# A change to a kernel

A Trainium2 kernel in raw Bass. Each change is traced through the code before it is run; then its result is given, and at the end why.

## The inputs

From the reference program:

~~~python
kernel_name = 'mk_decoder_postln_d2_seqx_r4_55ddc0'
~~~

The reference program's inputs, by name, type and shape:

~~~text
x: float32 [2, 1024, 256]
ctx_1024: float32 [2, 64, 256]
fside_BxSxS2_0: float32 [2, 1024, 64]
L0_attn_w_in: float32 [768, 256]
L0_attn_b_in: float32 [768]
L0_attn_conv_w: float32 [768, 3]
L0_attn_conv_b: float32 [768]
L0_attn_w1: float32 [64, 33]
L0_attn_b1: float32 [64]
L0_attn_w2: float32 [512, 64]
L0_attn_b2: float32 [512]
L0_attn_filt_bias: float32 [2, 256]
L0_attn_filt_decay: float32 [2, 256]
L0_attn_w_out: float32 [256, 256]
L0_attn_b_out: float32 [256]
L0_xattn_Wq: float32 [256, 256]
L0_xattn_bq: float32 [256]
L0_xattn_Wk: float32 [256, 256]
L0_xattn_bk: float32 [256]
L0_ffn_slot_init: float32 [64, 256]
L0_ffn_w1: float32 [512, 128]
L0_ffn_b1: float32 [128]
L0_ffn_w2: float32 [128, 64]
L0_ffn_b2: float32 [64]
L0_ffn_tau: float32 [1]
L0_ffn_Wih: float32 [768, 256]
L0_ffn_Whh: float32 [768, 256]
L0_ffn_bih: float32 [768]
L0_ffn_bhh: float32 [768]
L0_ffn_wq: float32 [256, 64]
L0_ffn_bq: float32 [64]
L0_ffn_wk: float32 [256, 64]
L0_ffn_bk: float32 [64]
L0_ffn_wv: float32 [256, 256]
L0_ffn_bv: float32 [256]
L0_ffn_ln_g: float32 [256]
L0_ffn_ln_b: float32 [256]
L0_ffn_wvp: float32 [256, 256]
L0_ffn_bvp: float32 [256]
L0_ffn_wo: float32 [256, 256]
L0_ffn_bo: float32 [256]
L1_attn_in_proj_w: float32 [768, 256]
L1_attn_in_proj_b: float32 [768]
L1_attn_out_proj_w: float32 [256, 256]
L1_attn_out_proj_b: float32 [256]
L1_xattn_Wq: float32 [256, 256]
L1_xattn_bq: float32 [256]
L1_xattn_Wk: float32 [256, 256]
L1_xattn_bk: float32 [256]
L1_xattn_Wv: float32 [256, 256]
L1_xattn_bv: float32 [256]
L1_xattn_beta_risk: float32 []
L1_xattn_beta_prio: float32 []
L1_xattn_beta_impl: float32 []
L1_ffn_gate_weight: float32 [32, 256]
L1_ffn_e_score_correction_bias: float32 [32]
L1_ffn_experts_gate_up: float32 [32, 256, 256]
L1_ffn_experts_down: float32 [32, 256, 128]
L1_ffn_shared_gate_w: float32 [256, 256]
L1_ffn_shared_up_w: float32 [256, 256]
L1_ffn_shared_down_w: float32 [256, 256]
~~~

## The kernel

This version passes the check below. Parts that the changes do not touch are left out, as marked.

~~~python
from contextlib import ExitStack
import math
import numpy as np
import concourse.bass as bass
from concourse import mybir
F32 = mybir.dt.float32
F32R = mybir.dt.float32r
ALU = mybir.AluOpType
ACT = mybir.ActivationFunctionType
AX = mybir.AxisListType
B, L, D = 2, 1024, 256
TOK = B * L
P = 128
TILES = TOK // P
UNITS = TILES // 2
# ... lines 16 to 27 left out
WARM_UPS = 2
# ... lines 29 to 46 left out
    def wait(self, value=None):
# ... lines 48 to 58 left out
def weights(nc, m, scope, tag, parts, flat=None):
# ... lines 60 to 74 left out
    w.loaded = nc.alloc_semaphore(f"{tag}_loaded") if flat is not None else new_semaphore(nc, m, f"{tag}_loaded")
    w.count = 16 * len(parts)
# ... lines 77 to 105 left out
                           ALU.mult, ALU.add).then_inc(m.w_cross.widened, 1)
def make_keys(t, m, bank):
    w, BK = m.w_cross, B * KEYS
    WkT, ctxT = buffers(w, "wkT ctxT")
    t.wait_ge(w.loaded, w.count)
    for e in range(KD):
        for k in range(KD):
            ins = t.matmul(m.PS[:, bank, e * BK:(e + 1) * BK], WkT[:, k, e * P:(e + 1) * P], ctxT[:, k, :],
                           start=k == 0, stop=k == KD - 1)
    ins.then_inc(w.keys, 1)
def copy_keys(a, m, bank):
    w, BK = m.w_cross, B * KEYS
    a.wait_ge(w.keys, 1)
    for e in range(KD):
        a.activation(w.KT[:, e, :], m.PS[:, bank, e * BK:(e + 1) * BK], ACT.Identity,
                     bias=col(m, f"x{w.layer}_bk", e)).then_inc(w.keyed, 1)
def fold_queries(t, m, bank):
    w, BK = m.w_cross, B * KEYS
    Wq, = buffers(w, "wq")
    t.wait_ge(w.keyed, KD)
    t.wait_ge(w.widened, KD)
    for k in range(KD):
        for e in range(KD):
            t.matmul(m.PS[:, bank, k * BK:(k + 1) * BK], Wq[:, e, k * P:(k + 1) * P], w.KT[:, e, :],
                     start=e == 0, stop=e == KD - 1)
    for e in range(KD):
        ins = t.matmul(m.PS[:, bank, KD * BK:(KD + 1) * BK], w.bq[:, e, :], w.KT[:, e, :], start=e == 0, stop=e == KD - 1)
    ins.then_inc(w.folded, 1)
def copy_folded(a, m, bank):
    w, BK = m.w_cross, B * KEYS
    a.wait_ge(w.folded, 1)
    a.activation(w.A[:, :, :], m.PS[:, bank, 0:(KD + 1) * BK].rearrange("p (k n) -> p k n", k=KD + 1),
                 ACT.Identity).then_inc(w.ready, 1)
def slot_weights(nc, d, m, scope):
    R = B * SLOTS
    m.w_route = weights(nc, m, scope, "sr", (
        ("w1m", [P, KD, P], chunks(d["f_w1"][D:2 * D, :])), ("w1", [P, KD, P], chunks(d["f_w1"][0:D, :])),
        ("slots", [SLOTS, D], d["slots2"][0:SLOTS, :]), ("w2", [P, SLOTS], d["f_w2"]), ("b2", [P, SLOTS], rows_of(d["f_b2"])),
        ("tau", [P, 1], rows_of(d["f_tau"]))))
    m.w_update = weights(nc, m, scope, "su", (
        ("slotsT", [P, KD, R], chunks(d["slotsT2"])), ("whh", [P, KD, 3 * D], chunks(d["f_whhT"])),
        ("wih", [P, KD, 3 * D], chunks(d["f_wihT"])), ("bih", [P, 3 * D], rows_of(d["f_bih"])),
        ("bhh", [P, 3 * D], rows_of(d["f_bhh"])), ("slots", [P, D], d["slots2"]),
        ("wq", [P, KD, 64], chunks(d["f_wq"])), ("wk", [P, KD, 64], chunks(d["f_wk"])), ("wv", [P, KD, D], chunks(d["f_wv"])),
        ("bv", [P, D], rows_of(d["f_bv"])), ("ln_g", [P, D], rows_of(d["f_ln_g"])), ("ln_b", [P, D], rows_of(d["f_ln_b"])),
        ("wvp", [P, KD, D], chunks(d["f_wvp"])), ("bvp", [P, D], rows_of(d["f_bvp"])), ("wo", [P, KD, D], chunks(d["f_wo"])),
        ("bo", [P, D], rows_of(d["f_bo"]))))
def axis_weights(nc, d, m):
    fw, iv = (x[:, :, :, :].rearrange("p c z n -> p (c z n)") for x in (m.FW, m.IV))
    m.w_axis = weights(nc, m, None, "aa", (("w", [P, KD, 3 * D], chunks(d["a_inT"])),
                                           ("bias", [P, 3 * D], rows_of(d["a_in_b"]))), flat=fw)
    m.w_axis_out = weights(nc, m, None, "ao", (("w", [P, KD, D], chunks(d["a_outT"])),
                                               ("bias", [P, D], rows_of(d["a_out_b"]))), flat=iv)
def col(m, name, j=0, rows=P):
    at = COLS[name][0] + j
    return m.cols[0:rows, at:at + 1]
def rows_of(vector, n=P):
# ... lines 163 to 171 stand in the diff
    s.mv = scope.enter_context(nc.sbuf_tensor(f"{tag}_mv", [P, UNITS, 2, 2], F32))
    s.std = scope.enter_context(nc.sbuf_tensor(f"{tag}_std", [P, UNITS, 2], F32))
    s.rstd = scope.enter_context(nc.sbuf_tensor(f"{tag}_rstd", [P, UNITS, 2], F32))
    s.shift = scope.enter_context(nc.sbuf_tensor(f"{tag}_shift", [P, UNITS, 2], F32))
    s.out_done, s.summed, s.stats, s.root, s.scaled, s.normed_first, s.normed_second, s.turned, s.xt_done = (
        new_semaphore(nc, m, f"{tag}_{n}") for n in
        ("out_done", "summed", "stats", "root", "scaled", "normed_first", "normed_second", "turned", "xt_done"))
    return s
def norm_sum(v, dve, m, s, u, bank, first=lambda: None):
    x = m.X[:, 2 * u:2 * u + 2, :]
    if bank is not None:
        v.wait_ge(s.out_done, u + 1)
        first()
        v.tensor_tensor(x, m.PS[:, bank, :].rearrange("p (i d) -> p i d", i=2), x, ALU.add).then_inc(s.summed, 1)
        v.wait_ge(s.summed, u + 1)
    for i in range(2):
        dve.mark(v.bn_stats(s.st[:, u % 2, i, :], m.X[:, 2 * u + i, :]))
    dve.wait()
    for i in range(2):
        v.bn_aggr(s.mv[:, u, i, :], s.st[:, u % 2, i, :]).then_inc(s.stats, 1)
def norm_root(a, m, s, u):
    a.wait_ge(s.stats, 2 * u + 2)
    a.activation(s.std[:, u, :], s.mv[:, u, :, 1], ACT.Sqrt, bias=m.eps[:, 0:1]).then_inc(s.root, 1)
def norm_scale(v, dve, s, u):
    v.wait_ge(s.root, u + 1)
    dve.chain(v.reciprocal(s.rstd[:, u, :], s.std[:, u, :]))
    v.scalar_tensor_tensor(s.shift[:, u, :], s.mv[:, u, :, 0], -1.0, s.rstd[:, u, :],
                           ALU.mult, ALU.mult).then_inc(s.scaled, 1)
def norm_first(v, m, s, u):
    v.wait_ge(s.scaled, u + 1)
    x = m.X[:, 2 * u, :]
    v.tensor_scalar(x, x, s.rstd[:, u, 0:1], s.shift[:, u, 0:1], ALU.mult, ALU.add).then_inc(s.normed_first, 1)
def norm_second(a, m, s, u):
    a.wait_ge(s.scaled, u + 1)
    x = m.X[:, 2 * u + 1, :]
    a.activation(x, x, ACT.Identity, bias=s.shift[:, u, 1:2], scale=s.rstd[:, u, 1:2]).then_inc(s.normed_second, 1)
def wait_normed(eng, s, units):
    eng.wait_ge(s.normed_first, units)
    eng.wait_ge(s.normed_second, units)
def norm_turn(t, m, s, u, banks):
    wait_normed(t, s, u + 1)
    if u >= 2:
        t.wait_ge(s.xt_done, u - 1)
    out = m.PS[:, banks[u % 2], :].rearrange("p (k i t) -> p k i t", k=KD, i=2)
    for k in range(KD):
        for i in range(2):
            ins = t.transpose(out[:, k, i, :], m.X[:, 2 * u + i, k * P:(k + 1) * P], m.ident[:, :])
    ins.then_inc(s.turned, 1)
def norm_copy(a, m, s, u, banks):
    a.wait_ge(s.turned, u + 1)
    a.activation(m.XT[:, :, 2 * u * P:(2 * u + 2) * P],
                 m.PS[:, banks[u % 2], :].rearrange("p (k t) -> p k t", k=KD), ACT.Identity).then_inc(s.xt_done, 1)
PAIRS = CLASSES // 2
ORDERS = 2
ORDER = (0, 3, 1, 2)
UPDATES = (4, 6, 2, 0, 1, 3)
POOL_UPDATES = (5, 7)
# ... lines 229 to 236 left out
def convolution_state(nc, m, scope):
# ... lines 238 to 245 left out
    UV = m.X[:, :, :].rearrange("p i d -> p (i d)").rearrange("p (s c r n) -> p s c r n", s=2, c=2, r=2)
# ... lines 247 to 260 left out
        a.activation(dst, v(block_), ACT.Copy, scale=factor).then_inc(cv.evens_scaled, 1)
# ... lines 262 to 270 left out
        a.activation(dst, v(block_), ACT.Copy, scale=factor).then_inc(cv.odds_scaled, 1)
# ... lines 272 to 325 left out
def hyena_prepare(nc, d, m):
# ... lines 327 to 333 left out
    with ExitStack() as scope:
# ... lines 335 to 353 left out
        with nc.Block(no_gpsimd_drain=True) as block:
            @block.sync
            def _(sp):
# ... lines 357 to 365 left out
                sp.dma_start(m.ident[:, :], d["ident"]).then_inc(loaded, 16)
                sp.dma_start(m.FW[:, :, :, :], d["forward"]).then_inc(m.transforms_loaded, 16)
# ... lines 368 to 383 left out
            def _(t):
# ... lines 385 to 395 left out
                def turn(c):
                    t.wait_ge(tapped, 2 * c + 2)
                    for j in range(4):
# ... lines 399 to 403 left out
                        for i in range(4):
                            at = (4 * (j % 2) + i) * P
                            ins = t.transpose(m.PS[:, 4 + j, i * P:(i + 1) * P],
                                              taps[:, c % 2, j // 2, at:at + P], m.ident[:, :])
# ... lines 408 to 518 left out
def hyena_convolve(nc, d, m):
# ... lines 520 to 531 left out
    with ExitStack() as scope:
        sem = lambda n: new_semaphore(nc, m, f"cv_{n}")
        sb = lambda n, shape: scope.enter_context(nc.sbuf_tensor(f"cv_{n}", shape, F32))
        FW, IV = m.FW, m.IV
        HS = sb("hs", [P, CLASSES, 2, 2 * D])
        Z = sb("z", [P, 2, 2, BANK])
        Q = sb("q", [P, 2, 4, BANK])
        order_step = sem("order_step")
        kept, products, joined, inverses, held, sums, combined, started, scaled, pool_added, added, pool_updated = (
            sem(n) for n in ("kept", "products", "joined", "inverses", "held", "sums", "combined", "started", "scaled",
                             "pool_added", "added", "pool_updated"))
        def combine(eng, k, which):
            eng.wait_ge(sums, 8 * (k + 1))
            if k:
                eng.wait_ge(added, PER_ORDER * (k // 2) + len(SECONDS) * (k % 2))
                eng.wait_ge(started, len(FIRSTS) * ((k + 1) // 2))
                if k > 1:
                    eng.wait_ge(scaled, 4 * (k // 2))
            one, two = ([Q[:, i, z, :] for z in range(4)] for i in range(2))
            terms = ((one[0], ALU.add, two[0]), (one[0], ALU.subtract, two[0]),
                     (one[2], ALU.add, two[2]), (one[2], ALU.subtract, two[2]),
                     (one[1], ALU.subtract, two[3]), (two[1], ALU.subtract, one[3]),
                     (one[1], ALU.add, two[3]), (two[1], ALU.add, one[3]))
            for to in which:
                x, op, y = terms[to]
                eng.tensor_tensor(G[to], x, y, op).then_inc(combined, 1)
        classes = lambda n: (ORDER[n % PAIRS], CLASSES - 1 - ORDER[n % PAIRS])
        with nc.Block(no_gpsimd_drain=True) as block:
            @block.sync
            def _(sp):
                load(sp, m.w_hyena_out)
                sp.wait_ge(spectra, 2 * PAIRS * (ORDERS + 1))
                x = d["x"].rearrange("(i p) d -> p i d", p=P)
                for g in range(GROUPS):
                    sp.dma_start(m.X[:, 4 * g:4 * g + 4, :], x[:, 4 * g:4 * g + 4, :]).then_inc(m.x_loaded[g], 16)
            @block.tensor
            def _(t):
                def complex_product(bank, M, c, re, im, sign):
                    plus, minus = (1, 2) if sign > 0 else (2, 1)
                    t.matmul(m.PS[:, bank, :], M[:, c, 0, :], re, start=True, stop=False)
                    t.matmul(m.PS[:, bank, :], M[:, c, minus, :], im, start=False, stop=True)
                    t.matmul(m.PS[:, bank + 1, :], M[:, c, 0, :], im, start=True, stop=False)
                    return t.matmul(m.PS[:, bank + 1, :], M[:, c, plus, :], re, start=False, stop=True)
                def forward(n):
                    for i, c in enumerate(classes(n)):
                        t.wait_ge(halves, 4 * n + 2 * i + 2)
                        if 0 < n <= PAIRS:
                            t.wait_ge(kept, 4 * n - 2 + 2 * i)
                        elif n > PAIRS:
                            t.wait_ge(products, 8 * (n - PAIRS) - 4 + 4 * i)
                        complex_product(2 * i, FW, c, U(n)[:, i, 0, :], U(n)[:, i, 1, :], -1).then_inc(spectra, 1)
                def inverse(r):
                    for i, c in enumerate(classes(r)):
                        t.wait_ge(joined, 4 * r + 2 * i + 2)
                        if r >= 1:
                            t.wait_ge(held, 4 * r - 2 + 2 * i)
                        complex_product(4 + 2 * i, IV, c, T[:, i, 0, :], T[:, i, 2, :], 1).then_inc(inverses, 1)
                t.wait_ge(m.transforms_loaded, 32)
                for n in range(PAIRS):
                    forward(n)
                for o in range(ORDERS):
# ... lines 593 to 599 stand in the diff
                        if s >= 1:
# ... lines 601 to 607 stand in the diff
                    for i, c in enumerate(classes(n)):
                        a.wait_ge(spectra, 2 * n + i + 1)
                        for r in range(2):
                            a.activation(HS[:, c, r, :], m.PS[:, 2 * i + r, :], ACT.Identity).then_inc(kept, 1)
                def hold(r):
                    for i in range(2):
                        a.wait_ge(inverses, 2 * r + i + 1)
                        if r >= 1 and i == 0:
                            a.wait_ge(sums, 4 * r)
                        for z in range(2):
                            a.activation(Z[:, i, z, :], m.PS[:, 4 + 2 * i + z, :], ACT.Identity).then_inc(held, 1)
                def start_sums(o):
                    a.wait_ge(combined, 16 * o + 8)
                    for block_, g, factor in FIRSTS:
                        a.activation(Y[:, block_, :], G[g], ACT.Copy, scale=factor(0)).then_inc(started, 1)
                def scale_last(o):
                    a.wait_ge(combined, 16 * o + 16)
                    for n, (block_, g, factor) in enumerate(theirs(FIRSTS) + theirs(SECONDS)):
                        a.activation(T[:, 0, n, :], G[g], ACT.Copy, scale=factor(1)).then_inc(scaled, 1)
                scale_odds(a, m, cv, 1)
                keep(0)
                keep(1)
                keep(2)
                scale_evens(a, m, cv, 1)
                scale_odds(a, m, cv, 2)
                keep(3)
                for o in range(ORDERS):
                    if o:
                        a.wait_ge(scaled, 4 * o)
                        scale_evens(a, m, cv, o + 1)
                        scale_odds(a, m, cv, 2 * (o + 1))
                    scale_odds(a, m, cv, 2 * (o + 1) + 1)
                    for s in range(PAIRS):
                        hold(PAIRS * o + s)
                        if s == 2:
                            start_sums(o)
                    scale_last(o)
            @block.gpsimd
            def _(pool):
                cv.own = Steps(pool, order_step)
                def join(r):
                    for i in range(2):
                        pool.wait_ge(products, 8 * r + 4 * i + 4)
                        pool.tensor_tensor(T[:, i, 0, :], T[:, i, 0, :], T[:, i, 1, :], ALU.subtract).then_inc(joined, 1)
                        pool.tensor_tensor(T[:, i, 2, :], T[:, i, 2, :], T[:, i, 3, :], ALU.add).then_inc(joined, 1)
                def sum_pair(r, which=(0, 1, 2, 3)):
                    pool.wait_ge(held, 4 * (r + 1))
                    if r >= 2:
                        pool.wait_ge(combined, 8 * (r // 2))
                    for to in which:
                        pool.tensor_tensor(Q[:, r % 2, to, :], Z[:, 0, to // 2, :], Z[:, 1, to // 2, :],
                                           SUM_OPS[to]).then_inc(sums, 1)
                for n in (2, 3):
                    even_sums(pool, m, cv, n)
                for o in range(ORDERS):
                    n, r = PAIRS * (o + 1), PAIRS * o
# ... lines 664 to 746 left out
                    gather(2 * o)
                    sum_too(r + 3, (1, 3))
                    combine(v, 2 * o + 1, range(6))
                    gather(2 * o + 1)
                    update(o)
def hyena_out(nc, d, m):
    banks = (4, 5)
    with ExitStack() as scope:
        sem = lambda n: new_semaphore(nc, m, f"ho_{n}")
        W, bias = buffers(m.w_hyena_out, "w bias")
        loaded, count = m.w_hyena_out.loaded, m.w_hyena_out.count
        s = norm_state(nc, m, scope, "ho")
        step, biased, vturned, vcopied = (sem(n) for n in ("step", "biased", "vturned", "vcopied"))
        with nc.Block(no_gpsimd_drain=True) as block:
            @block.sync
            def _(sp):
                load(sp, m.w_cross)
            @block.gpsimd
            def _(pool):
                pool.wait_ge(loaded, count)
                for u in range(UNITS):
                    pool.wait_ge(m.x_loaded[u // 2], 16)
                    xu = m.X[:, 2 * u:2 * u + 2, :]
                    pool.tensor_tensor(xu, xu, bias[:, :].unsqueeze(1).to_broadcast([P, 2, D]), ALU.add).then_inc(biased, 1)
                widen_bq(pool, m)
            @block.tensor
            def _(t):
                def turn(u):
                    if u >= 2:
                        t.wait_ge(vcopied, u - 1)
                    b, a = u // 4, 2 * (u % 4)
                    for k in range(KD):
                        for i in range(2):
                            at = b * D + k * P
                            ins = t.transpose(m.PS[:, 6 + u % 2, (2 * k + i) * P:(2 * k + i + 1) * P],
                                              m.V[:, 2, a + i, at:at + P], m.ident[:, :])
                    ins.then_inc(vturned, 1)
                def project(u):
                    t.wait_ge(vcopied, u + 1)
                    if u >= 4:
                        t.wait_ge(s.summed, u - 3)
                    for i in range(2):
                        for k in range(KD):
                            ins = t.matmul(m.PS[:, u % 4, i * D:(i + 1) * D],
                                           m.XT[:, k, (2 * u + i) * P:(2 * u + i + 1) * P], W[:, k, :],
                                           start=k == 0, stop=k == KD - 1)
                    ins.then_inc(s.out_done, 1)
                t.wait_ge(loaded, count)
                for u in range(UNITS + 3):
                    if u < UNITS:
                        turn(u)
                    if 1 <= u <= UNITS:
                        project(u - 1)
                    if u >= 3:
                        norm_turn(t, m, s, u - 3, banks)
                    if u == UNITS:
                        t.wait_ge(s.summed, UNITS - 2)
# ... lines 804 to 809 stand in the diff
                    if u < UNITS:
                        a.wait_ge(vturned, u + 1)
                        a.activation(m.XT[:, :, 2 * u * P:(2 * u + 2) * P],
                                     m.PS[:, 6 + u % 2, :].rearrange("p (k t) -> p k t", k=KD),
                                     ACT.Identity).then_inc(vcopied, 1)
                    if 1 <= u <= UNITS:
                        norm_root(a, m, s, u - 1)
                    if 2 <= u <= UNITS + 1:
                        norm_second(a, m, s, u - 2)
                    if u >= 3:
                        norm_copy(a, m, s, u - 3, banks)
                    if u == UNITS:
                        copy_keys(a, m, 0)
                    if u == UNITS + 1:
                        copy_folded(a, m, 1)
            @block.vector
            def _(v):
                dve = Steps(v, step)
                for u in range(UNITS + 1):
                    if u < UNITS:
                        v.wait_ge(biased, u + 1)
                        norm_sum(v, dve, m, s, u, u % 4)
                    if u >= 1:
                        norm_scale(v, dve, s, u - 1)
                        norm_first(v, m, s, u - 1)
def cross_attend(nc, d, m, layer):
    BK = B * KEYS
    tag = f"x{layer}"
    turn_banks = (6, 7)
    with ExitStack() as scope:
        sem = lambda n: new_semaphore(nc, m, f"{tag}_{n}")
        sb = lambda n, shape: scope.enter_context(nc.sbuf_tensor(f"{tag}_{n}", shape, F32))
        ctxT, A = m.w_cross.by_name["ctxT"], m.w_cross.A
        loaded, count = m.w_cross.loaded, m.w_cross.count
        S, mx, den = sb("s", [P, GROUPS, 4, KEYS]), sb("mx", [P, GROUPS, 4]), sb("den", [P, GROUPS, 4])
        W, WT = sb("w", [P, TILES, BK]), sb("wT", [P, 2, BANK])
        s = norm_state(nc, m, scope, tag)
        zeroed, step, scored, shifted, raised, weighted, wturned, wcopied = (sem(n) for n in (
            "zeroed", "step", "scored", "shifted", "raised", "weighted", "wturned", "wcopied"))
        if layer:
            VAL = sb("val", [P, D])
            WvT, bv, beta, table = buffers(m.w_cross, "wvT bv beta table")
            biased, valued, betas, tabled = sem("biased"), sem("valued"), sem("betas"), sem("tabled")
        else:
            VAL, = buffers(m.w_cross, "val")
        with nc.Block(no_gpsimd_drain=True) as block:
            @block.sync
            def _(sp):
                if layer:
                    sp.dma_start(m.gate[:, :, :], chunks(d["gateT"])).then_inc(m.gate_loaded, 16)
                    for h in range(2):
                        load_expert(sp, d, m, 0, h)
                else:
                    load(sp, m.w_route)
                    load(sp, m.w_update)
            @block.gpsimd
            def _(pool):
                if not layer:
                    pool.memset(W[:, :, :], 0.0).then_inc(zeroed, 1)
                else:
                    pool.wait_ge(loaded, count)
# ... lines 871 to 881 left out
            def _(t):
                if layer:
                    t.wait_ge(loaded, count)
# ... lines 885 to 898 left out
                def attend(g):
# ... lines 900 to 902 left out
                    for i in range(4):
                        ins = t.transpose(m.PS[:, 2, i * P:(i + 1) * P], W[:, 4 * g + i, :], m.ident[:, :])
# ... lines 905 to 919 left out
                else:
                    t.wait_ge(loaded, count)
# ... lines 922 to 960 left out
            def _(v):
                dve = Steps(v, step)
                if layer:
                    v.wait_ge(loaded, count)
# ... lines 965 to 968 left out
                def shift(g):
# ... lines 970 to 978 left out
                    dve.chain(v.tensor_reduce(mx[:, g, :], raw, AX.X, ALU.max))
                    v.tensor_tensor(sg, raw, mx[:, g, :].unsqueeze(2).to_broadcast([P, 4, KEYS]),
                                    ALU.subtract).then_inc(shifted, 1)
                def weigh(g):
                    v.wait_ge(raised, g + 1)
                    sg, b = S[:, g, :, :], g // 2
                    dve.chain(v.tensor_reduce(den[:, g, :], sg, AX.X, ALU.add))
# ... lines 986 to 1009 left out
def slot_route(nc, d, m):
    with ExitStack() as scope:
# ... lines 1012 to 1014 left out
        loaded, count = m.w_route.loaded, m.w_route.count
# ... lines 1016 to 1022 left out
        with nc.Block(no_gpsimd_drain=True) as block:
# ... lines 1024 to 1030 left out
            def _(t):
                t.wait_ge(loaded, count)
# ... lines 1033 to 1054 left out
                def collect(g):
# ... lines 1056 to 1060 left out
                    for i in range(4):
                        ins = t.transpose(m.PS[:, 4, i * P:(i + 1) * P], m.AL[:, 4 * g + i, :], m.ident[:, :])
                    ins.then_inc(turned, 1)
                    for i in range(4 * g, 4 * g + 4):
                        first, last = i == 0, i == TILES - 1
                        t.matmul(m.PS[:, 6, 0:D], m.AL[:, i, :], m.X[:, i, :], start=first, stop=last)
# ... lines 1067 to 1075 left out
            def _(a):
                a.wait_ge(loaded, count)
# ... lines 1078 to 1097 left out
            def _(v):
                dve = Steps(v, step)
                v.wait_ge(loaded, count)
# ... lines 1101 to 1106 left out
                def pick(g):
# ... lines 1108 to 1123 left out
                    dve.chain(v.tensor_reduce(den[:, q, :], ex[:, q, :, :], AX.X, ALU.add))
# ... lines 1125 to 1132 left out
def slot_update(nc, d, m):
    R = B * SLOTS
    with ExitStack() as scope:
# ... lines 1136 to 1140 left out
        loaded, count = m.w_update.loaded, m.w_update.count
# ... lines 1142 to 1150 left out
        with nc.Block(no_gpsimd_drain=True) as block:
            @block.gpsimd
            def _(pool):
                pool.memset(AB[:, :], 0.0).then_inc(zeroed, 1)
                pool.wait_ge(loaded, count)
                pool.tensor_tensor(m.X[:, :, :], m.X[:, :, :], bo[:, :].unsqueeze(1).to_broadcast([P, TILES, D]),
                                   ALU.add).then_inc(bo_added, 1)
            @block.tensor
            def _(t):
                def turn(src, bank, done):
                    for k in range(KD):
                        ins = t.transpose(m.PS[:, bank, k * R:(k + 1) * R], src[:, k * P:(k + 1) * P], m.ident[:, :])
                    ins.then_inc(done, 1)
                t.wait_ge(loaded, count)
# ... lines 1165 to 1191 left out
                t.transpose(m.PS[:, 0, 0:R], AB[:, :], m.ident[:, :]).then_inc(made["ab_turned"], 1)
# ... lines 1193 to 1208 left out
            def _(a):
                def copy_turned(dst, bank, turned, done):
                    a.wait_ge(turned, 1)
                    a.activation(dst, m.PS[:, bank, 0:KD * R].rearrange("p (k r) -> p k r", k=KD), ACT.Identity).then_inc(done, 1)
# ... lines 1213 to 1230 left out
            def _(v):
# ... lines 1232 to 1234 left out
                dve.chain(v.reciprocal(den[:, :], den[:, :]))
                v.tensor_scalar(si[:, :], m.PS[:, 6, 0:D], den[:, 0:1], None, ALU.mult).then_inc(made["si"], 1)
                v.wait_ge(loaded, count)
                dve.chain(tt(bih[:, 0:2 * D], bih[:, 0:2 * D], bhh[:, 0:2 * D], ALU.add))
                v.wait_ge(made["gates"], 1)
                tt(rz[:, :], m.PS[:, 1, :], bih[:, 0:2 * D], ALU.add).then_inc(made["rz_in"], 1)
                dve.mark(tt(hn[:, :], m.PS[:, 3, 0:D], bhh[:, 2 * D:3 * D], ALU.add))
                dve.chain(tt(y[:, :], m.PS[:, 2, 0:D], bih[:, 2 * D:3 * D], ALU.add))
                v.wait_ge(made["rz"], 1)
                dve.chain(tt(hn[:, :], hn[:, :], rz[:, 0:D], ALU.mult))
                tt(hn[:, :], hn[:, :], y[:, :], ALU.add).then_inc(made["cell_in"], 1)
                v.wait_ge(made["cell"], 1)
                dve.chain(tt(new[:, :], slots[:, :], hn[:, :], ALU.subtract))
                dve.chain(tt(new[:, :], new[:, :], rz[:, D:2 * D], ALU.mult))
                tt(new[:, :], new[:, :], hn[:, :], ALU.add).then_inc(made["new"], 1)
                v.wait_ge(made["qkv"], 1)
                tt(val[:, :], m.PS[:, 2, 0:D], bv[:, :], ALU.add).then_inc(made["val"], 1)
                v.wait_ge(made["scores"], 1)
                dve.chain(v.tensor_reduce(mx[:, :], m.PS[:, 3, 0:SLOTS], AX.X, ALU.max))
                v.tensor_scalar(mx[:, :], mx[:, :], -0.125, None, ALU.mult).then_inc(made["top"], 1)
                v.wait_ge(made["exps"], 1)
                v.wait_ge(zeroed, 1)
                dve.chain(v.reciprocal(sm[:, :], sm[:, :]))
                for b in range(B):
                    part = slice(b * SLOTS, (b + 1) * SLOTS)
                    v.tensor_scalar(AB[part, part], ex[part, :], sm[part, 0:1], None, ALU.mult).then_inc(made["ab"], 1)
                v.wait_ge(made["comm"], 1)
                v.wait_ge(made["new"], 1)
                dve.chain(tt(y[:, :], m.PS[:, 1, 0:D], new[:, :], ALU.add))
                dve.chain(v.bn_stats(st[:, :], y[:, :]))
                v.bn_aggr(mv[:, :], st[:, :]).then_inc(made["stats"], 1)
                v.wait_ge(made["root"], 1)
                dve.chain(v.reciprocal(std[:, :], std[:, :]))
                v.wait_ge(made["stats"], 1)
                dve.chain(v.tensor_scalar(y[:, :], y[:, :], mv[:, 0:1], std[:, 0:1], ALU.subtract, ALU.mult))
                dve.chain(tt(y[:, :], y[:, :], ln_g[:, :], ALU.mult))
                tt(y[:, :], y[:, :], ln_b[:, :], ALU.add).then_inc(made["y"], 1)
                v.wait_ge(made["values"], 1)
                tt(sv[:, :], m.PS[:, 2, 0:D], bvp[:, :], ALU.add).then_inc(made["sv"], 1)
                v.wait_ge(bo_added, 1)
                v.wait_ge(made["out"], 1)
                v.tensor_copy(m.SO[:, :], m.PS[:, 3, 0:D])
def slot_out(nc, d, m):
    banks = (4, 5)
    with ExitStack() as scope:
        s = norm_state(nc, m, scope, "so")
        step = new_semaphore(nc, m, "so_step")
        with nc.Block(no_gpsimd_drain=True) as block:
            @block.tensor
            def _(t):
                for u in range(UNITS + 2):
                    if u < UNITS:
                        if u >= 4:
                            t.wait_ge(s.summed, u - 3)
                        for i in range(2):
                            at = (2 * u + i) * P
                            ins = t.matmul(m.PS[:, u % 4, i * D:(i + 1) * D], m.AT[:, at:at + P], m.SO[:, :], start=True, stop=True)
# ... lines 1292 to 1297 stand in the diff
            @block.vector
            def _(v):
                norm_vector_side(v, Steps(v, step), m, s)
SLOT_PARTS = [slot_route, slot_update, slot_out]
def norm_scalar_step(a, m, s, u, banks):
    if u < UNITS:
        norm_root(a, m, s, u)
    if 1 <= u <= UNITS:
        norm_second(a, m, s, u - 1)
    if u >= 2:
        norm_copy(a, m, s, u - 2, banks)
def norm_scalar_side(a, m, s, banks):
    for u in range(UNITS + 2):
        norm_scalar_step(a, m, s, u, banks)
def norm_vector_side(v, dve, m, s):
    for u in range(UNITS + 1):
        if u < UNITS:
            norm_sum(v, dve, m, s, u, u % 4)
        if u >= 1:
            norm_scale(v, dve, s, u - 1)
            norm_first(v, m, s, u - 1)
def axis_attend(nc, d, m):
    J = TILES // B
    with ExitStack() as outer:
        OT = outer.enter_context(nc.sbuf_tensor("OT", [P, KD, TOK], F32))
        with ExitStack() as scope:
            sem = lambda n: new_semaphore(nc, m, f"aa_{n}")
            sb = lambda n, shape: scope.enter_context(nc.sbuf_tensor(f"aa_{n}", shape, F32))
            W, bias = buffers(m.w_axis, "w bias")
            loaded, count = m.w_axis.loaded, m.w_axis.count
            qk, val = sb("qk", [P, 2, B, 2 * D]), sb("val", [P, 3, B, D])
            prod, S, mx, den = sb("prod", [P, 2, B, B, D]), sb("s", [P, 3, B, B, HEADS]), sb("mx", [P, 2, B, HEADS]), sb("den", [P, 2, B, HEADS])
            pv, out = sb("pv", [P, B, B, D]), sb("out", [P, 3, B, D])
            step, projected, biased, shifted, raised, weighted, mixed, attended, turned, copied = (sem(n) for n in (
                "step", "projected", "biased", "shifted", "raised", "weighted", "mixed", "attended", "turned", "copied"))
            OTv = OT[:, :, :].rearrange("p k (s j t) -> p k s j t", s=B, j=J)
            with nc.Block(no_gpsimd_drain=True) as block:
                @block.sync
                def _(sp):
                    load(sp, m.w_axis_out)
                    load(sp, m.w_cross)
                @block.tensor
                def _(t):
                    def project(j):
                        if j >= 2:
                            t.wait_ge(biased, 3 * (j - 1))
                        at = 3 * (j % 2)
                        for s in range(B):
                            tile = (j + J * s) * P
                            for k in range(KD):
                                t.matmul(m.PS[:, at + s, :], m.XT[:, k, tile:tile + P], W[:, k, 0:2 * D], start=k == 0, stop=k == KD - 1)
                            for k in range(KD):
                                ins = t.matmul(m.PS[:, at + 2, s * D:(s + 1) * D], m.XT[:, k, tile:tile + P], W[:, k, 2 * D:3 * D],
                                               start=k == 0, stop=k == KD - 1)
                        ins.then_inc(projected, 1)
                    def turn(j):
                        t.wait_ge(attended, j + 1)
                        if j >= 2:
                            t.wait_ge(copied, j - 1)
                        for k in range(KD):
                            for s in range(B):
                                ins = t.transpose(m.PS[:, 6 + j % 2, (2 * k + s) * P:(2 * k + s + 1) * P],
                                                  out[:, j % 3, s, k * P:(k + 1) * P], m.ident[:, :])
                        ins.then_inc(turned, 1)
                    t.wait_ge(loaded, count)
# ... lines 1363 to 1392 left out
                def _(v):
                    dve = Steps(v, step)
                    v.wait_ge(loaded, count)
                    def score(j):
# ... lines 1397 to 1402 left out
                        v.tensor_tensor(val[:, j % 3, :, :], m.PS[:, 3 * q + 2, :].rearrange("p (s n) -> p s n", s=B),
                                        bias[:, 2 * D:].unsqueeze(1).to_broadcast([P, B, D]), ALU.add).then_inc(biased, 1)
                        v.wait_ge(biased, 3 * (j + 1))
                        for s in range(B):
                            dve.mark(v.tensor_tensor(prod[:, q, s, :, :], qk[:, q, s, 0:D].unsqueeze(1).to_broadcast([P, B, D]),
                                                     qk[:, q, :, D:2 * D], ALU.mult))
                        dve.wait()
                        dve.chain(v.tensor_reduce(S[:, j % 3].rearrange("p s t h -> p (s t h)"),
                                                  prod[:, q].rearrange("p s t (h c) -> p (s t h) c", h=HEADS), AX.X, ALU.add))
                        dve.chain(v.tensor_tensor(mx[:, q, :, :], S[:, j % 3, :, 0, :], S[:, j % 3, :, 1, :], ALU.max))
                        v.tensor_tensor(S[:, j % 3], S[:, j % 3], mx[:, q, :, :].unsqueeze(2).to_broadcast([P, B, B, HEADS]),
                                        ALU.subtract).then_inc(shifted, 1)
                    def weigh(j):
                        q = j % 2
                        v.wait_ge(raised, j + 1)
                        dve.chain(v.tensor_tensor(den[:, q, :, :], S[:, j % 3, :, 0, :], S[:, j % 3, :, 1, :], ALU.add))
                        dve.chain(v.reciprocal(den[:, q, :, :], den[:, q, :, :]))
                        v.tensor_tensor(S[:, j % 3], S[:, j % 3], den[:, q, :, :].unsqueeze(2).to_broadcast([P, B, B, HEADS]),
                                        ALU.mult).then_inc(weighted, 1)
                    for j in range(J + 1):
                        if j < J:
                            score(j)
                        if j >= 1:
                            weigh(j - 1)
        axis_out(nc, d, m, OT)
def axis_out(nc, d, m, OT):
    banks = (4, 5)
    with ExitStack() as scope:
        sem = lambda n: new_semaphore(nc, m, f"ao_{n}")
        W, bias = buffers(m.w_axis_out, "w bias")
        loaded, count = m.w_axis_out.loaded, m.w_axis_out.count
        s = norm_state(nc, m, scope, "ao")
        step, biased = sem("step"), sem("biased")
        with nc.Block(no_gpsimd_drain=True) as block:
            @block.gpsimd
            def _(pool):
                pool.wait_ge(loaded, count)
                for u in range(UNITS):
                    xu = m.X[:, 2 * u:2 * u + 2, :]
                    pool.tensor_tensor(xu, xu, bias[:, :].unsqueeze(1).to_broadcast([P, 2, D]), ALU.add).then_inc(biased, 1)
                widen_bq(pool, m)
            @block.tensor
            def _(t):
                t.wait_ge(loaded, count)
                for u in range(UNITS + 2):
                    if u < UNITS:
                        if u >= 4:
                            t.wait_ge(s.summed, u - 3)
                        for i in range(2):
                            at = (2 * u + i) * P
                            for k in range(KD):
                                ins = t.matmul(m.PS[:, u % 4, i * D:(i + 1) * D], OT[:, k, at:at + P], W[:, k, :],
                                               start=k == 0, stop=k == KD - 1)
                        ins.then_inc(s.out_done, 1)
                    if u >= 2:
                        norm_turn(t, m, s, u - 2, banks)
                    if u == 2:
# ... lines 1460 to 1465 stand in the diff
                    norm_scalar_step(a, m, s, u, banks)
                    if u == 2:
                        copy_keys(a, m, 6)
                    if u == 4:
                        copy_folded(a, m, 7)
            @block.vector
            def _(v):
                dve = Steps(v, step)
                for u in range(UNITS + 1):
                    if u < UNITS:
                        v.wait_ge(biased, u + 1)
                        norm_sum(v, dve, m, s, u, u % 4)
                    if u >= 1:
                        norm_scale(v, dve, s, u - 1)
                        norm_first(v, m, s, u - 1)
def expert_weights(nc, m, mem):
    sb = lambda n, shape, dt=F32: mem.enter_context(nc.sbuf_tensor(n, shape, dt))
    m.XS = [sb(f"XT_{z}", [P, KD, TOK], F32R) for z in ("high", "low")]
    m.GU, m.DN = [sb(f"gu{h}", [P, KD, 2 * P]) for h in range(2)], [sb(f"dn{h}", [P, D]) for h in range(2)]
    m.GUS = [[sb(f"gu{h}{z}", [P, KD, 2 * P], F32R) for z in ("high", "low")] for h in range(2)]
    m.DNS = [[sb(f"dn{h}{z}", [P, D], F32R) for z in ("high", "low")] for h in range(2)]
    m.gate, m.score = sb("gate", [P, KD, EXPERTS]), sb("score", [P, TILES, EXPERTS])
    m.w_loaded, m.w_high, m.w_split = ([new_semaphore(nc, m, f"w_{n}{h}") for h in range(2)] for n in ("loaded", "high", "split"))
    m.gate_loaded, m.logits, m.x_high, m.x_low, m.scored = (
        new_semaphore(nc, m, n) for n in ("gate_loaded", "logits", "x_high", "x_low", "scored"))
def load_expert(sp, d, m, it, h):
    sp.dma_start(m.GU[h][:, :, :], d["guT"][2 * it + h].rearrange("(k p) n -> p k n", p=P)).then_inc(m.w_loaded[h], 16)
    sp.dma_start(m.DN[h][:, :], d["dnT"][2 * it + h]).then_inc(m.w_loaded[h], 16)
def weights_high(a, m, it, h):
    a.wait_ge(m.w_loaded[h], it * 32 + 32)
    for dst, src in ((m.GUS[h][0], m.GU[h]), (m.DNS[h][0], m.DN[h])):
        a.activation(dst[:], src[:], ACT.Copy).then_inc(m.w_high[h], 1)
def weights_low(pool, m, it, h):
    pool.wait_ge(m.w_high[h], 2 * it + 2)
    for dst, src in ((m.GUS[h], m.GU[h]), (m.DNS[h], m.DN[h])):
        pool.tensor_tensor(dst[1][:], src[:], dst[0][:].bitcast(F32), ALU.subtract).then_inc(m.w_split[h], 1)
def x_high(a, m, g):
    part = slice(g * BANK, (g + 1) * BANK)
    a.activation(m.XS[0][:, :, part], m.XT[:, :, part], ACT.Copy).then_inc(m.x_high, 1)
def x_low(pool, m, g):
    part = slice(g * BANK, (g + 1) * BANK)
    pool.wait_ge(m.x_high, g + 1)
    pool.tensor_tensor(m.XS[1][:, :, part], m.XT[:, :, part], m.XS[0][:, :, part].bitcast(F32),
                       ALU.subtract).then_inc(m.x_low, 1)
def gate_logits(t, m, g, bank):
    for i in range(4 * g, 4 * g + 4):
        for k in range(KD):
            ins = t.matmul(m.PS[:, bank, i * EXPERTS:(i + 1) * EXPERTS], m.XT[:, k, i * P:(i + 1) * P], m.gate[:, k, :],
                           start=k == 0, stop=k == KD - 1)
    ins.then_inc(m.logits, 1)
def experts(nc, d, m):
    ROUNDS = ALL_E // 2
    UPR = 2 * GROUPS
    GS = EXPERTS // GROUPS_E
    PARTS = ((0, 0), (0, 1), (1, 0))
    out = d["out"].rearrange("(i p) d -> p i d", p=P)
    with ExitStack() as scope:
# ... lines 1523 to 1534 left out
        with nc.Block(no_gpsimd_drain=True) as block:
            @block.sync
            def _(sp):
# ... lines 1538 to 1542 left out
                for u in range(0, UNITS, 2):
                    wait_normed(sp, s, u + 2)
                    sp.dma_start(out[:, 2 * u:2 * u + 4, :], m.X[:, 2 * u:2 * u + 4, :]).then_inc(stored, 16)
                sp.wait_ge(stored, 16 * UNITS // 2)
# ... lines 1547 to 1593 left out
            def _(a):
# ... lines 1595 to 1619 left out
                for u in range(UNITS + 1):
                    if u < UNITS:
# ... lines 1622 to 1625 left out
            def _(v):
# ... lines 1627 to 1634 left out
                def accumulate(it, u, half, shared=False):
# ... lines 1636 to 1638 left out
                    for i in (2 * half, 2 * half + 1):
                        x = m.X[:, 4 * g + i, :]
# ... lines 1641 to 1658 left out
                def route(n):
                    if n == 0:
                        dve.chain(v.tensor_tensor(biased_score[:, :, :], m.score[:, :, :],
                                                  ebias[:, :].unsqueeze(1).to_broadcast([P, TILES, EXPERTS]), ALU.add))
                        dve.chain(v.tensor_reduce(group[:, :, 0:GROUPS_E], grouped(biased_score[:, :, :]), AX.X, ALU.max))
# ... lines 1664 to 1686 left out
                    elif n == 5:
                        dve.chain(v.tensor_tensor(rest[:, :, 0:EXPERTS], rest[:, :, 0:EXPERTS], masked[:, :, 0:EXPERTS], ALU.not_equal))
                        dve.chain(v.tensor_tensor(m.score[:, :, :], m.score[:, :, :], rest[:, :, 0:EXPERTS], ALU.mult))
                        dve.chain(v.tensor_reduce(den[:, :], m.score[:, :, :], AX.X, ALU.add))
# ... lines 1691 to 1708 left out
                for u in range(UPR):
# ... lines 1710 to 1715 left out
                    if u >= UPR - 2:
                        for n in range(0, UNITS - 2) if u == UPR - 2 else (UNITS - 2, UNITS - 1):
                            norm_scale(v, dve, s, n)
                            norm_first(v, m, s, n)
def build(nc, d):
    with ExitStack() as mem:
# ... lines 1722 to 1724 left out
        m.X, m.XT = sb("X", [P, TILES, D]), sb("XT", [P, KD, TOK])
        m.ident, m.cols, m.eps, m.ones = sb("ident", [P, P]), sb("cols", [P, NCOLS]), sb("eps", [P, 1]), sb("ones", [P, P])
        m.PS = mem.enter_context(nc.psum_tensor("PS", [P, 8, BANK], F32))
        m.FW, m.IV = sb("FW", [P, CLASSES, 3, P]), sb("IV", [P, CLASSES, 3, P])
        with ExitStack() as hyena:
# ... lines 1730 to 1732 left out
            m.H = m.X[:, :, :].rearrange("p i d -> p (i d)").rearrange("p (a n) -> p a n", n=BANK)
# ... lines 1734 to 1750 left out
def constants():
# ... lines 1752 to 1761 left out
    return {"peT": peT, "negt": negt, "forward": forward, "inverse": inverse, "ident": np.eye(P)}
# ... lines 1763 to 1811 left out
~~~

## The check

Each version is built for the chip and then run in the instruction-level simulator with its race detector on. The run must end, and the outputs must be finite and agree with the reference within bounds. A version can fail by a data race, a semaphore race, a deadlock, NaN or inf, wrong values, a read of memory that it has not written, or a refusal by the build. The simulator fills memory that was never written with NaN and refuses most reads of bytes that still belong to an earlier tile. The race detector takes semaphore waits and drains, with what follows from them, as order. Queue order serves between TensorE's matmuls and transposes, except in the row-tile case below; on another engine it does not order a compute instruction's write after an earlier compute instruction's read, whatever the distance. It also counts as data races, when nothing orders them, two engines on one PSUM bank and 32-partition quadrant, reads included; two matmuls from different row tiles of one tiling mode into one bank and quadrant; and two Pool instructions in which different Q7 cores both read or both write the same 16 partitions, the cores being counted from each operand's start partition. A wait on an engine's compute instruction covers its earlier compute instructions. Most reads of SBUF or PSUM bytes last written under another tensor's name are refused, padding included.

## Change 1, to the kernel above

~~~diff
--- before.py
+++ after.py
@@ -163,9 +163,9 @@
     return vector.rearrange("(o n) -> o n", o=1).to_broadcast([n, vector.shape[0]])
 def chunks(matrix):
     return matrix.rearrange("(k p) n -> p k n", p=P)
-def warm_up(t, m, bank):
-    for _ in range(WARM_UPS):
-        t.matmul(m.PS[:, bank, :], m.ident[:, :], m.FW[:, 0:2, 0:2, :], start=True, stop=True)
+def warm_up(t, m, bank, rhs, count=WARM_UPS):
+    for _ in range(count):
+        t.matmul(m.PS[:, bank, :], m.ident[:, :], rhs, start=True, stop=True)
 def norm_state(nc, m, scope, tag):
     s = Record()
     s.st = scope.enter_context(nc.sbuf_tensor(f"{tag}_st", [P, 2, 2, 6], F32))
@@ -593,7 +593,7 @@
                     if o:
                         t.wait_ge(products, 8 * PAIRS * o)
                         t.wait_ge(cv.mixed, 4 * (o + 1) + 4)
-                        warm_up(t, m, 0)
+                        warm_up(t, m, 0, m.FW[:, 0:2, 0:2, :])
                     for s in range(PAIRS + 1):
                         if s < PAIRS:
                             forward(PAIRS * (o + 1) + s)
@@ -601,7 +601,7 @@
                             inverse(PAIRS * o + s - 1)
                 t.wait_ge(products, 8 * PAIRS * ORDERS)
                 t.wait_ge(added, PER_ORDER * ORDERS)
-                warm_up(t, m, 0)
+                warm_up(t, m, 0, m.FW[:, 0:2, 0:2, :])
             @block.scalar
             def _(a):
                 def keep(n):
@@ -804,6 +804,8 @@
                         make_keys(t, m, 0)
                     if u == UNITS + 1:
                         fold_queries(t, m, 1)
+                wait_normed(t, s, UNITS)
+                warm_up(t, m, 2, m.X[:, 0:2, :], 1)
             @block.scalar
             def _(a):
                 for u in range(UNITS + 3):
@@ -1292,6 +1294,8 @@
                         ins.then_inc(s.out_done, 1)
                     if u >= 2:
                         norm_turn(t, m, s, u - 2, banks)
+                wait_normed(t, s, UNITS)
+                warm_up(t, m, 2, m.X[:, 0:2, :], 1)
             @block.scalar
             def _(a):
                 norm_scalar_side(a, m, s, banks)
@@ -1460,6 +1464,8 @@
                         make_keys(t, m, 6)
                     if u == 4:
                         fold_queries(t, m, 7)
+                wait_normed(t, s, UNITS)
+                warm_up(t, m, 2, m.X[:, 0:2, :], 1)
             @block.scalar
             def _(a):
                 for u in range(UNITS + 2):
~~~

### Trace

1. The diff, hunk by hunk.
   - `warm_up` gains the parameters `rhs` and `count=WARM_UPS`. The fixed operand `m.FW[:, 0:2, 0:2, :]` becomes `rhs`.
   - `hyena_convolve`, before order 1: the call passes the same FW slice explicitly, bank 0.
   - `hyena_convolve`, tail: the same, bank 0.
   - `hyena_out`, end of the tensor queue: `wait_normed(t, s, UNITS)`, then one matmul into bank 2 from `m.ident` and `m.X[:, 0:2, :]`.
   - `slot_out`, end of the tensor queue: the same two lines.
   - `axis_out`, end of the tensor queue: the same two lines.

2. Signature and old calls. Both printed old calls now give `rhs`, and `count` falls back to `WARM_UPS = 2`. The instructions in `hyena_convolve` are therefore unchanged: two matmuls into bank 0 from FW. Could a call with three arguments remain? None is printed. Omitted lines cannot be checked, and the verdict does not rest on them.

3. Shape and legality of the new matmul. UNITS = TILES // 2 = (2048 // 128) // 2 = 8. `m.X` is `[P, TILES, D]` = [128, 16, 256] in F32, so `m.X[:, 0:2, :]` is 128 partitions by 2 × 256 = 512 moving columns. The stationary `m.ident` is [128, 128] F32. The output `m.PS[:, 2, :]` is [128, 512] fp32, 2048 bytes, exactly one bank; the Trainium skill's PSUM page allows a matmul output up to one bank. Does a 3-D moving operand against a flat output pose a problem? The FW call has a 4-D moving operand [128, 2, 2, 128] against the same flat output, with the same count of 512, so the element counts agree here in the same manner. Both operands are in SBUF, and the dtypes match. The contraction is over all 128 rows, so no separate row tiles arise.

4. `hyena_out`: does the wait ever end? `normed_first` gains 1 in each `norm_first`, called for units 0 to 7 by the vector loop `range(UNITS + 1)`, reaching 8. `normed_second` gains 1 in each `norm_second(a, m, s, u - 2)` for u = 2 to 9, also 8. Neither needs anything the tensor queue issues after the new wait: `norm_sum(7)` needs `out_done` ≥ 8, from `project(7)` at u = 8. `norm_turn` at u = 10 handles unit 7 and already runs `wait_normed(t, s, 8)`. The new wait is met when reached. The semaphores have one incrementing engine each, and no clear is added.

5. `hyena_out`: bank 2. `project(u)` writes bank u % 4, so bank 2 belongs to units 2 and 6. Vector reads it in `norm_sum(2)` and `norm_sum(6)`. Could the new matmul meet the read of unit 6? `norm_first(7)` follows `norm_sum(6)` on the vector queue, and its increment is the eighth of `normed_first`. The wait for 8 covers the vector's earlier instructions, that read included. Vector's last PSUM read is bank 3, unit 7, which is covered too. Scalar uses banks 6 and 7 for `vturned` copies, 4 and 5 for `norm_copy`, 0 in `copy_keys` and 1 in `copy_folded`. None is bank 2. The folded bank 1 may still be under copy at that moment; it is another bank.

6. `hyena_out`: the read of X. Tile 0 is last written by `norm_first(0)` on vector and tile 1 by `norm_second(0)` on scalar. Counts of 8 on both cover the first increments. Pool's biasing of unit 0 precedes `norm_sum(0)` through `v.wait_ge(biased, u + 1)`. The bytes carry the name X, and they are finite normalized values. No later writer of units 0 or 1 stands in this block: `norm_scale` writes `s.rstd` and `s.shift` only.

7. `slot_out`. The tensor loop writes bank u % 4 for u = 0 to 7, with `s.summed` ≥ u - 3 from u = 4; for u = 6 that is 3, so unit 2 has left bank 2. At u = 9, `norm_turn` for unit 7 waits for 8 and 8. Vector runs `norm_vector_side`: `norm_sum(6)` reads bank 2 at loop step 6, and `norm_first(7)` at step 8 gives the eighth increment. Scalar runs `norm_scalar_side`, with `norm_second(7)` at u = 8 and `norm_copy` on banks 4 and 5 only. The matmul on bank 2 is ordered after the last read. Neither vector nor scalar depends on it, so no cycle forms.

8. `axis_out`. Bank 2 again serves units 2 and 6; keys use bank 6 and the folding bank 7, while `norm_turn` uses 4 and 5. The u = 9 trip runs `norm_turn` for unit 7 with the same waits. Pool's `biased` additions to X for all units precede their `norm_sum`. `widen_bq` is called after them; the printed part shows it writing through `m.w_cross.widened`, whose wait belongs to `fold_queries` at u = 4. The new matmul does not touch what `widen_bq` writes.

9. Across the block end: the new matmul carries no increment. Might the next block write X or read bank 2 while it is in flight? After `hyena_out`, `norm_sum` writes X in a later block only behind `out_done`, an increment on a later tensor instruction; the TensorE page states that matmuls start and complete in program order. After `axis_out`, `cross_attend` with a layer has Pool waiting on `loaded`, and possibly touching X in omitted lines; `experts` also changes X from vector. What separates them is the end of the `nc.Block`, where `no_gpsimd_drain=True` exempts only the GpSimd drain, leaving the tensor queue drained. The tail `warm_up` of `hyena_convolve` ends a block with the same kind of unsignalled matmul. No semaphore wait is lost, since the diff removes none.

10. Accumulation state and values. `start=True, stop=True` overwrites bank 2 and leaves bits set over all columns. Could a later user accumulate onto that? Printed later matmuls begin with `start=k == 0`, `start=e == 0`, `start=first` or `start=True`, so each group resets; the transposes into bank 2 in `attend` overwrite. Nothing reads the identity product: every printed reader of bank 2 follows a fresh tensor write in its own phase. Inside the three blocks no new matmul falls between an open group's first and last, because it stands after the loops.

11. Weighing. No deadlock, shape fault, stale operand or bank conflict was found. The riskiest access is the write to bank 2 against vector's read in `norm_sum(6)`, closed by `wait_normed(t, s, UNITS)`, whose eighth `normed_first` lies behind that read. What remains is the block-end drain and unseen callers of `warm_up`. The forecast is a pass.

Verdict before the run: it passes the check (chance of passing: 93 in 100).

### Result

The version passed the check.

## Why change 1 passed

A near version failed with a data race:

~~~text
RaceCondition: Single-core race (core 0)
READ(FW) without proper synchronization with prior op WRITE(FW) that updates aa_loaded to 16, but this READ only waited on aa_loaded >= 0. The prior op is SDMA packets on HWDGE queue of SP (qSPDynamicHW) engines 0,1,2,3,4,5,6,7,8,9,10,11,12,13,14,15 (#44 on engine 0).
Prior Instruction I-2360 :  SP DMACopy out=[dt.float32@FW_set:[[3072, 128], [768, 2], [1, 768]]] in=[dt.float32@in_a_inT_set:[[768, 128], [98304, 2], [1, 768]]] queue=qSPDynamicHW mode=Copy oob_is_err=True cce_op=AluOpType.bypass single_packet=False ant_dge_precooked=True  update:S[aa_loaded]+=16
[cut]
~~~

From that version to this one:

~~~diff
--- before.py
+++ after.py
@@ -164,7 +164,7 @@
 def chunks(matrix):
     return matrix.rearrange("(k p) n -> p k n", p=P)
-def warm_up(t, m, bank, count=WARM_UPS):
+def warm_up(t, m, bank, rhs, count=WARM_UPS):
     for _ in range(count):
-        t.matmul(m.PS[:, bank, :], m.ident[:, :], m.FW[:, 0:2, 0:2, :], start=True, stop=True)
+        t.matmul(m.PS[:, bank, :], m.ident[:, :], rhs, start=True, stop=True)
 def norm_state(nc, m, scope, tag):
     s = Record()
@@ -594,5 +594,5 @@
                         t.wait_ge(products, 8 * PAIRS * o)
                         t.wait_ge(cv.mixed, 4 * (o + 1) + 4)
-                        warm_up(t, m, 0)
+                        warm_up(t, m, 0, m.FW[:, 0:2, 0:2, :])
                     for s in range(PAIRS + 1):
                         if s < PAIRS:
@@ -602,5 +602,5 @@
                 t.wait_ge(products, 8 * PAIRS * ORDERS)
                 t.wait_ge(added, PER_ORDER * ORDERS)
-                warm_up(t, m, 0)
+                warm_up(t, m, 0, m.FW[:, 0:2, 0:2, :])
             @block.scalar
             def _(a):
@@ -806,5 +806,5 @@
                         fold_queries(t, m, 1)
                 wait_normed(t, s, UNITS)
-                warm_up(t, m, 2, 1)
+                warm_up(t, m, 2, m.X[:, 0:2, :], 1)
             @block.scalar
             def _(a):
@@ -1296,5 +1296,5 @@
                         norm_turn(t, m, s, u - 2, banks)
                 wait_normed(t, s, UNITS)
-                warm_up(t, m, 2, 1)
+                warm_up(t, m, 2, m.X[:, 0:2, :], 1)
             @block.scalar
             def _(a):
@@ -1466,5 +1466,5 @@
                         fold_queries(t, m, 7)
                 wait_normed(t, s, UNITS)
-                warm_up(t, m, 2, 1)
+                warm_up(t, m, 2, m.X[:, 0:2, :], 1)
             @block.scalar
             def _(a):
~~~

The riskiest point is the operand of the added matmuls. `axis_weights` lays `m.w_axis` over FW with `flat=fw`, so after the convolution FW becomes a DMA target.

The near version's `warm_up` always read `m.FW[:, 0:2, 0:2, :]`. The message pairs such a read with SP's write of `in_a_inT` into FW, whose completion raises `aa_loaded` by 16; the reader had waited only for `aa_loaded >= 0`. `wait_normed` says nothing about that load. The message, as far as it is shown, does not name the reader. It is likely the call in `slot_out`: nothing on its printed tensor queue waits for `aa_loaded`, whereas `axis_attend` has `t.wait_ge(loaded, count)` before `axis_out`. The line that starts the load is left out.

Here the three new calls pass `m.X[:, 0:2, :]`. Tiles 0 and 1 are last written by `norm_first(0)` and `norm_second(0)`, and `wait_normed(t, s, UNITS)` covers both. It also puts the bank 2 write after the vector's read in `norm_sum(6)`. The two `warm_up` calls that still read FW stand in `hyena_convolve`, like the reads in `forward`, behind `t.wait_ge(m.transforms_loaded, 32)`.

The deciding rule comes from the message, and the Trainium skill's DMA page agrees: only the full semaphore count shows that a DMA's data has landed.

On a chip. No chip run of this version is shown, and a pass in the simulator leaves that open.

The trace in hindsight. The forecast was right. Steps 5 and 6 decided it: eight increments on each norm semaphore cover the bank 2 read and the writes to tiles 0 and 1. The recounted values (8 units, 512 columns, bank 2 for units 2 and 6, unit 7 in bank 3) hold. The trace never noted that FW is reused through `flat=fw`, so it did not see why the operand was changed to X. Step 9 rested on a guess about what `no_gpsimd_drain=True` leaves drained. It also passed over the step from `slot_out` to `axis_out`, where Pool writes X without waiting on `out_done`. The pass settles those doubts for the checker only.

To carry over. When a dummy matmul is added in later phases, check whether its operand's buffer has been handed to another tensor's load by then, and whether the tensor queue waits for that load or reads bytes covered by a wait it already makes.
